# A change to a kernel

A Trainium2 kernel in raw Bass. Each change is traced through the code before it is run; then its result is given, and at the end why.

## The inputs

The reference program's inputs, by name, type and shape:

~~~text
x: float32 [625, 768]
src: int32 [10000]
dst: int32 [10000]
edge_type_4: int32 [10000]
L0_gnn_W1: float32 [4, 768, 768]
L0_gnn_root1: float32 [768, 768]
L0_gnn_b1: float32 [768]
L0_gnn_W2: float32 [4, 768, 768]
L0_gnn_root2: float32 [768, 768]
L0_gnn_b2: float32 [768]
L0_gnn_W3: float32 [4, 768, 768]
L0_gnn_root3: float32 [768, 768]
L0_gnn_b3: float32 [768]
L1_gnn_W1: float32 [768, 768]
L1_gnn_b1: float32 [768]
L1_gnn_W2: float32 [768, 768]
L1_gnn_b2: float32 [768]
L2_gnn_W1: float32 [768, 1024]
L2_gnn_a_src1: float32 [4, 256]
L2_gnn_a_dst1: float32 [4, 256]
L2_gnn_b1: float32 [1024]
L2_gnn_g1: float32 [1024]
L2_gnn_be1: float32 [1024]
L2_gnn_Wr1: float32 [768, 1024]
L2_gnn_br1: float32 [1024]
L2_gnn_W2: float32 [1024, 768]
L2_gnn_a_src2: float32 [1, 768]
L2_gnn_a_dst2: float32 [1, 768]
L2_gnn_b2: float32 [768]
L2_gnn_g2: float32 [768]
L2_gnn_be2: float32 [768]
L2_gnn_Wr2: float32 [1024, 768]
L2_gnn_br2: float32 [768]
L3_gnn_W1: float32 [768, 768]
L3_gnn_a_src1: float32 [8, 96]
L3_gnn_a_dst1: float32 [8, 96]
L3_gnn_b1: float32 [768]
L3_gnn_W2: float32 [768, 768]
L3_gnn_a_src2: float32 [1, 768]
L3_gnn_a_dst2: float32 [1, 768]
L3_gnn_b2: float32 [768]
~~~

## The kernel

This version passes the check below. Parts that the changes do not touch are left out, as marked.

~~~python
from contextlib import ExitStack
import concourse.bass as bass
from concourse import mybir
F32 = mybir.dt.float32
F32R = mybir.dt.float32r
BF16 = mybir.dt.bfloat16
FP16 = mybir.dt.float16
I32 = mybir.dt.int32
I16 = mybir.dt.int16
ALU = mybir.AluOpType
ACT = mybir.ActivationFunctionType
N = 625
D = 768
E = 10000
BP = 125
NB = N // BP
KC = D // 128
HW = 384
NREL = 4
RLAYERS = 3
PAIR_BASE = 4096
ET = E // BP
SWEEP = 27
CHUNKS = -(-ET // SWEEP)
ETP = SWEEP * CHUNKS
HID = 1024
HEADS2, C2 = 4, 256
HEADS3, C3 = 8, 96
WRING = 10
OH_RING = 3
RAW = 5
NEG = -1.0e30
LN_EPS = 1e-5
SLOPE = 0.2
L0_CHUNKS = 2 * KC * (NREL + 1)
PIECES1 = [(0, 384), (384, 384), (768, 256)]
PIECES = [(0, 384), (384, 384)]
K8 = HID // 128
def gemm_chunks(k, pieces):
    return k * len(pieces)
BASE_L1 = RLAYERS * L0_CHUNKS
BASE_L2 = BASE_L1 + 2 * gemm_chunks(KC, PIECES)
# ... lines 43 to 48 stand in the diff
class Attention:
    def __init__(self, before, heads, c, k, pieces, residual, chunk, loops):
        g = before
        self.index = g.index + 1 if g else 0
        self.heads, self.c, self.k, self.pieces, self.residual, self.chunk = heads, c, k, pieces, residual, chunk
        self.loops = loops
        self.w = c + 1
        if heads == 1:
            self.groups = [[(0, HW, HW + 1, 0)], [(0, 0, HW, 0)]]
        else:
            n = 512 // self.w
            n = max(i for i in range(1, n + 1) if heads % i == 0)
            self.groups = [[(h, h * self.w, self.w, (h - h0) * self.w) for h in range(h0, h0 + n)]
                           for h0 in range(0, heads, n)]
        self.per_group = len(self.groups[0])
        self.ring = 3 if self.index == 0 else 5
        self.gemm0 = g.gemm0 + len(g.banks) if g else 0
        self.head0 = g.head0 + g.heads if g else 0
        self.group0 = g.group0 + len(g.groups) if g else 0
        self.used0 = g.used0 + (g.heads * NB - len(g.groups) if g.heads > 1 else 0) if g else 0
        n = len(pieces)
        self.banks = [b % 8 for b in range(NB * n)] + (list(range(NB)) * n if residual else [])
        self.end = chunk + (2 if residual else 1) * n * k
# ... lines 72 to 80 stand in the diff
    def used_count(self, h, k):
        return self.used0 + h * NB + k + 1 - h // self.per_group
Q0 = Attention(None, HEADS2, C2, KC, PIECES1, True, BASE_L2, True)
Q1 = Attention(Q0, 1, D, K8, PIECES, True, BASE_L2B, True)
Q2 = Attention(Q1, HEADS3, C3, KC, PIECES, False, BASE_L3, False)
Q3 = Attention(Q2, 1, D, KC, PIECES, False, BASE_L3 + 2 * KC, False)
class Memory:
    def __init__(self, nc):
        base = (nc.sbuf_base + 63) // 64 * 64
        def at(name, shape, dt, offset):
            return nc.alloc_sbuf_tensor_at(name, shape, dt, offset=base + offset)
        self.ident = at("ident", [128, 128], F32, 0)
        self.ones = at("ones", [128, 16], F32, 512)
        small = 576
        wh = 2688
        wl = wh + WRING * HW * 4
        raw = wl + WRING * HW * 4
        x = raw + RAW * HW * 4
        xn = x + 30016
        ah = xn + D * NB * 4
        al = ah + 50016
        ci = al + 50016
        h = ci + 6272
        bias = h + 6144
        tail = bias + 9216
        assert base + tail + 4096 <= nc.sbuf_usable_end
        self.wh = at("w_hi", [128, WRING, HW], F32R, wh)
        self.wl = at("w_lo", [128, WRING, HW], F32R, wl)
        self.raw = at("w_raw", [128, RAW, HW], F32, raw)
        self.xh = at("xT_hi", [128, KC, N], F32R, x)
        self.xl = at("xT_lo", [128, KC, N], F32R, x + 15008)
        self.xn = at("x_nat", [128, NB, D], F32, xn)
        self.ah = at("adj_hi", [128, NREL, NB, N], F32R, ah)
        self.al = at("adj_lo", [128, NREL, NB, N], F32R, al)
# ... lines 115 to 128 left out
        self.typ_f = at("typ_f", [128, ETP], F32, edges + 1664)
        self.val_f = at("val_f", [128, ETP], F32, edges + 2016)
        self.tmp_f = at("tmp_f", [128, ETP], F32, edges + 2368)
        self.dstp_f = at("dst_of_pair", [128, 2, ETP], F32, edges + 2720)
        self.inv = [at(f"inv_degree{r}", [128, N], F32, ah + 39520 + 2528 * r) for r in range(NREL - 1)]
        self.inv.append(at("inv_degree3", [128, N], F32, tail))
        self.stats = at("ln_stats", [128, NB, 2, 6], F32, small)
        self.mv = at("ln_mean_var", [128, NB, 2], F32, small + 256)
        self.std = at("ln_std", [128, NB], F32, small + 320)
        self.dinv = at("gcn_dinv", [128, NB], F32, small + 384)
        self.deg = at("gcn_deg", [128, NB], F32, small + 448)
        self.xres = at("x_residual", [128, NB, D], F32, ah)
        self.ch = at("gcn_counts_hi", [128, NB, N], F32R, ah + 15360)
        self.cl = at("gcn_counts_lo", [128, NB, N], F32R, ah + 27904)
        self.cf = at("gcn_counts", [128, NB, N], F32, ah + 56416)
        self.bias1 = at("gcn_bias", [128, 2, D], F32, bias)
        self.diag = at("mask_diagonal", [128, BP], F32, ah + 68928)
        self.feat = at("features", [128, 1028 * NB], F32, ah + 15360)
        self.resid = at("residual_product", [128, NB, HID], F32, ah + 35936)
        self.prob = at("probs", [128, 5, N], F32, ah + 56416)
        self.score = at("scores", [128, 3, N], F32, ah + 68928)
        self.rows = at("score_rows", [128, 2, 2 * N], F32, ah + 76448)
        self.mask_loop = at("mask_loops", [128, NB, N], BF16, ah + 86464)
        self.mask_plain = at("mask_plain", [128, NB, N], BF16, ah + 92736)
        self.cnt_loop = at("counts_loops", [128, NB, N], I16, bias)
        self.par = [at("par0", [128, HID], F32, h), at("par1", [128, HID], F32, tail),
                    at("par2", [128, HID], F32, ah + 56416 + 7520), at("par3", [128, HID], F32, x + 40000)]
        self.par0b = at("par0b", [128, D], F32, h + 3072)
        self.xh8 = at("x8T_hi", [128, K8, N], F32R, x)
        self.xl8 = at("x8T_lo", [128, K8, N], F32R, x + 20000)
        cols = small + 512
        (self.al_src, self.al_dst, self.al_src2, self.al_max, self.row1, self.row2, self.al_sum) = (
            at(n, [128, NB, HEADS3], F32, cols + 160 * i) for i, n in enumerate(
                ("al_src", "al_dst", "al_src_slope", "al_max", "row_steep", "row_flat", "al_sum")))
# ... lines 163 to 168 stand in the diff
    with ctx:
        nc.disable_value_cache = True
        mem = Memory(nc)
        ps = ctx.enter_context(nc.psum_tensor("psum", [128, 8 * 512], F32))
        def sem(name):
            return ctx.enter_context(nc.semaphore(name))
        consts_ready = sem("consts_ready")
        edges_loaded = sem("edges_loaded")
        x_loaded = sem("x_loaded")
        bias_loaded = sem("bias_loaded")
        edges_ready = sem("edges_ready")
        onehot_ready = sem("onehot_ready")
        onehot_used = sem("onehot_used")
        sweep_done = sem("sweep_done")
        sweep_read = sem("sweep_read")
        decoded = sem("decoded")
        zeroed = sem("zeroed")
        ctot_begun = sem("ctot_begun")
        degree_done = sem("degree_done")
        inv_ready = sem("inv_ready")
        adj_scaled = sem("adj_scaled")
        adj_hi_ready = sem("adj_hi_ready")
        adj_lo_ready = sem("adj_lo_ready")
        raw_loaded = [sem(f"raw_loaded{i}") for i in range(RAW)]
        w_hi_ready = sem("w_hi_ready")
        w_lo_ready = sem("w_lo_ready")
        w_used = sem("w_used")
        pool_turn = sem("pool_turn")
        turned = sem("turned")
        xT_hi_ready = sem("xT_hi_ready")
        xT_lo_ready = sem("xT_lo_ready")
        h_done = sem("h_done")
        h_hi_ready = sem("h_hi_ready")
        h_lo_ready = sem("h_lo_ready")
# ... lines 203 to 207 left out
        stored = sem("stored")
# ... lines 209 to 213 left out
        loops_added = sem("loops_added")
        gcn_hi_ready = sem("gcn_hi_ready")
        gcn_lo_ready = sem("gcn_lo_ready")
        counts_kept = sem("counts_kept")
        gdeg_done = sem("gdeg_done")
        gdeg_ready = sem("gdeg_ready")
        gsqrt_ready = sem("gsqrt_ready")
        dinv_ready = sem("dinv_ready")
        UNITS = 2 * NB
        T_L1 = UNITS * (1 + RLAYERS)
        H_LAYER = 2 * NREL * NB
        H_L1 = RLAYERS * H_LAYER
        TAIL = N - 512
        SWEEP_BANKS = [(5, 512, N), (6, 512, N)] + [(m, 0, 512) for m in range(NB)]
        XRES_AT, BIAS1_AT = 175, 190
        MASK_HALVES = ((0, 3 * BP), (3 * BP, N))
        def bank(b, a=0, e=512, p=BP):
            return ps[0:p, b * 512 + a:b * 512 + e]
        def rows(t, m, a, e):
            return t[0:BP, m, a:e]
        def nodes(m):
            return slice(m * BP, (m + 1) * BP)
        def unit(k, m, i):
            return [(c, m) for c in range(i * (k // 2), (i + 1) * (k // 2))]
        def unit_out(t, u):
            return t[:, u[0][0]:u[-1][0] + 1, nodes(u[0][1])]
        def unit_in(b, u):
            return ps[:, b * 512:b * 512 + len(u) * BP].rearrange("p (c n) -> p c n", c=len(u))
        def unit_bank(m, i):
            return 5 + (2 * m + i) % 3
        block = ctx.enter_context(nc.Block())
        gemm_done = sem("gemm_done")
        gemm_read = sem("gemm_read")
        params_loaded = sem("params_loaded")
# ... lines 248 to 253 stand in the diff
        rows_read = sem("rows_read")
        exp_done = sem("exp_done")
        prob_ready = sem("prob_ready")
        prob_used = sem("prob_used")
        part_done = sem("part_done")
        part_read = sem("part_read")
        bias_added = sem("bias_added")
        mask_done = sem("mask_done")
        mask_read = sem("mask_read")
        layer_ready = sem("layer_ready")
        elu_in = sem("elu_in")
        elu_out = sem("elu_out")
        T_Q = [T_L1 + (1 + i) * UNITS for i in range(4)]
        def score_pieces(off):
            for m in range(NB):
                a, e = off + m * BP, off + (m + 1) * BP
                cut = -(-(a + 1) // 512) * 512
                for p, q in ((a, min(e, cut)), (cut, e)):
                    if q > p:
                        yield m, p, q, p - a, q - a
        def feat(q, m, h0=0, h1=None):
            v = mem.feat[0:BP, 0:NB * q.heads * q.w].rearrange("p (m h w) -> p m h w", m=NB, h=q.heads)
            return v[:, m, h0:q.heads if h1 is None else h1, 0:q.c]
        def feat_flat(q, m, a, e):
            v = mem.feat[0:BP, 0:NB * q.heads * q.w].rearrange("p (m n) -> p m n", m=NB)
            return v[:, m, a:e]
        def features_of(q, piece):
            a, width = piece
            h, out = a // q.c, []
            while h * q.c < a + width:
                p, e = max(a, h * q.c), min(a + width, (h + 1) * q.c)
                out.append((h, p - h * q.c, e - h * q.c, p - a))
                h += 1
# ... lines 287 to 296 left out
        def _(sp):
# ... lines 298 to 303 left out
            def load(c, slot, first=False):
                if not first:
# ... lines 306 to 308 left out
            for c in range(RAW):
                load(c, c, first=True)
# ... lines 311 to 328 left out
            for m in range(NB):
                sp.wait_ge(normed[5], m + 1)
                sp.dma_start(o[:, m, :], mem.xres[0:BP, m, :]).then_inc(stored, 16)
            sp.wait_ge(stored, 16 * NB)
        @block.gpsimd
        def _(pool):
# ... lines 335 to 344 left out
            def split(c, slot, raw_slot, turn, first=False):
                if not first:
# ... lines 347 to 353 left out
            for c in range(WRING):
                split(c, c, c % RAW, c // RAW + 1, first=True)
# ... lines 356 to 386 left out
        def _(act):
# ... lines 388 to 393 left out
            def read_sweep(done, free, s):
                for j, (b, a, e) in enumerate(SWEEP_BANKS):
# ... lines 396 to 404 left out
                    nc.scalar.activation(o, i, ACT.Copy).then_inc(sweep_read, 1)
            def h_hi(i, slot, scale=None):
                act.wait_ge(h_done, i + 1)
                if scale is None:
                    nc.scalar.activation(mem.hh[0:BP, slot, :], bank(5 + slot, 0, HW), ACT.Copy
                                         ).then_inc(h_hi_ready, 1)
                else:
                    nc.scalar.activation(mem.hh[0:BP, slot, :], bank(5 + slot, 0, HW), ACT.Copy, scale=scale
                                         ).then_inc(h_hi_ready, 1)
            for m in range(NB):
                turn_hi(0, KC, mem.xh, ACT.Copy, m)
# ... lines 416 to 420 left out
            nc.scalar.activation(mem.ctot[0:BP, :, :], mem.cnt[0:BP, 0, :, :], ACT.Copy).then_inc(ctot_begun, 1)
            def adjacency_hi(r, m):
                act.wait_ge(adj_scaled, r * NB + m + 1)
                nc.scalar.activation(mem.ah[0:BP, r, m, :], mem.cnt[0:BP, r, m, :], ACT.Copy).then_inc(adj_hi_ready, 1)
# ... lines 425 to 447 left out
            def norm(n, source, dest):
                def stage(m):
                    act.wait_ge(shift_ready[n], m + 1)
                    nc.scalar.activation(dest(m), source(m), ACT.Identity, bias=mem.shift[0:BP, m:m + 1],
                                         scale=mem.std[0:BP, m:m + 1]).then_inc(normed[n], 1)
                return stage
            def hi(t, k, dst, func=ACT.Copy):
# ... lines 455 to 459 left out
            def gcn_hi(m):
                if m == 0:
                    act.wait_ge(out_read, RLAYERS * 10)
                nc.scalar.activation(mem.ch[0:BP, m, :], mem.cf[0:BP, m, :], ACT.Copy).then_inc(gcn_hi_ready, 1)
# ... lines 464 to 476 left out
            def load_row(name, row, width):
                act.dma_start(row[0:BP, 0:width],
# ... lines 479 to 481 left out
            def split_hi(end):
                for c in range(chunks_split[0], min(end, NCHUNKS)):
                    act.wait_ge(raw_loaded[c % RAW], 16 * (c // RAW + 1))
                    act.wait_ge(w_used, c - WRING + 1)
                    nc.scalar.activation(mem.wh[:, c % WRING, :], mem.raw[:, c % RAW, :], ACT.Copy
                                         ).then_inc(w_hi_ready, 1)
                chunks_split[0] = max(chunks_split[0], min(end, NCHUNKS))
            def attention(q, later):
                n = len(q.pieces)
                flat = mem.flat[0 if q.index == 0 else 1]
                def read_rows(h):
                    act.wait_ge(rows_done, q.head0 + h + 1)
                    if h >= 2:
                        act.wait_ge(exp_done, 2 * (q.head0 + h - 1) * NB)
                    a = q.rows_col(h)
                    nc.scalar.activation(mem.rows[0:BP, h % 2, :], ps[0:BP, a:a + 2 * N], ACT.Copy
                                         ).then_inc(rows_read, 1)
                def exps(j):
                    h, k = j // NB, j % NB
                    if k == 0:
                        act.wait_ge(rows_read, q.head0 + h + 1)
                        act.wait_ge(cols_ready, q.head0 + h + 1)
                    if j >= 3:
                        act.wait_ge(prob_ready, q.head0 * NB + j - 2)
                    nc.scalar.activation(mem.score[0:BP, j % 3, :], mem.rows[0:BP, h % 2, 0:N], ACT.Exp,
                                         bias=mem.al_src[0:BP, k, h:h + 1]).then_inc(exp_done, 1)
                    if j >= 2:
                        act.wait_ge(top_ready, q.head0 * NB + j - 1)
                    nc.scalar.activation(flat[0:BP, j % 2, :], mem.rows[0:BP, h % 2, N:2 * N], ACT.Exp,
                                         bias=mem.al_src2[0:BP, k, h:h + 1]).then_inc(exp_done, 1)
                for g, bank_ in enumerate(q.banks):
                    piece, m = g // NB, g % NB
                    if m == (NB - 1 if piece == 0 else 0):
                        split_hi(q.chunk + (piece + 1) * q.k + 4)
                    act.wait_ge(gemm_done, q.gemm0 + g + 1)
                    a, width = q.pieces[piece % n]
                    b = bank(bank_, 0, width)
                    if piece >= n:
                        ins = nc.scalar.activation(mem.resid[0:BP, m, a:a + width], b, ACT.Copy)
                    elif a % q.c == 0 and width % q.c == 0:
                        ins = nc.scalar.activation(feat(q, m, a // q.c, (a + width) // q.c),
                                                   b.rearrange("p (h c) -> p h c", c=q.c), ACT.Copy)
                    else:
                        for h, p, e, off in features_of(q, (a, width)):
                            ins = nc.scalar.activation(feat_flat(q, m, h * q.w + p, h * q.w + e),
                                                       b[:, off:off + e - p], ACT.Copy)
                    ins.then_inc(gemm_read, 1)
                    if m == NB - 1 and piece == n:
                        act.wait_ge(al_ready, (q.head0 + q.heads) * 2 * NB)
                        for args in later:
                            load_row(*args)
                    if m == NB - 1 and (piece, q.index) in READ_ROWS:
                        read_rows(READ_ROWS[piece, q.index])
                    if q.residual and g == len(q.banks) - NB - 1:
                        for j in range(3):
# ... lines 537 to 547 stand in the diff
            act.wait_ge(out_done, RLAYERS * 10 + 4 * NB)
            for args in (("L2_gnn_a_src1", par[0], HID), ("L2_gnn_a_dst1", par[1], HID)):
                load_row(*args)
            in_steps((std(1), 0), (norm(1, x_nat, x_res), 1), (hi(T_Q[0], KC, mem.xh), 2))
            act.wait_ge(counts_kept, 1)
            for args in (("L2_gnn_be1", par[2], HID), ("L2_gnn_br1", par[3], HID)):
                load_row(*args)
            attention(Q0, [("L2_gnn_b1", par[0], HID), ("L2_gnn_g1", par[1], HID)])
            in_steps((std(2), 0), (norm(2, lambda m: feat(Q0, m), lambda m: feat(Q0, m)), 1),
                     (hi(T_Q[1], K8, mem.xh8), 3))
            act.wait_ge(layer_ready, NB)
            act.wait_ge(bias_added, NB)
            for args in (("L2_gnn_a_src2", par[0], D), ("L2_gnn_a_dst2", mem.par0b, D),
                         ("L2_gnn_b2", par[1], D), ("L2_gnn_br2", par[3], D)):
                load_row(*args)
            attention(Q1, [("L2_gnn_g2", par[0], D), ("L2_gnn_be2", mem.par0b, D)])
            def q1_out(m):
                return feat_flat(Q1, m, 0, D)
            in_steps((std(3), 0), (norm(3, q1_out, q1_out), 1), (std(4), 2), (norm(4, q1_out, x_res), 3),
                     (hi(T_Q[2], KC, mem.xh), 4))
            for args in (("L3_gnn_a_src1", par[0], D), ("L3_gnn_a_dst1", mem.par0b, D), ("L3_gnn_b1", par[1], D)):
                load_row(*args)
            attention(Q2, [])
            def elu_exp(m):
                act.wait_ge(part_read, (Q2.group0 + 1) * NB + m + 1)
                nc.scalar.activation(mem.feat[0:BP, m * D:(m + 1) * D], mem.resid[0:BP, m, 0:D], ACT.Exp
                                     ).then_inc(elu_out, 1)
            in_steps((elu_exp, 0), (hi(T_Q[3], KC, mem.xh), 2))
            for args in (("L3_gnn_a_src2", par[0], D), ("L3_gnn_a_dst2", mem.par0b, D), ("L3_gnn_b2", par[1], D)):
                load_row(*args)
            attention(Q3, [])
            in_steps((std(5), 0), (norm(5, x_nat, x_res), 1))
        @block.vector
        def _(dve):
# ... lines 582 to 653 left out
            for r in range(NREL):
                dve.wait_ge(degree_done, r + 1)
                nc.vector.tensor_scalar(mem.inv[r][0:BP, :], ps[0:BP, r * 1024:r * 1024 + N], 1.0, None, ALU.max
# ... lines 657 to 661 left out
            def scale(r, m):
# ... lines 663 to 672 left out
            for m in range(NB):
                scale(0, m)
# ... lines 675 to 678 left out
            def h_lo(i, slot, scale=None):
                dve.wait_ge(h_hi_ready, i + 1)
                o, p, h = mem.hl[0:BP, slot, :], bank(5 + slot, 0, HW), mem.hh[0:BP, slot, :].bitcast(F32)
                if scale is None:
                    nc.vector.tensor_tensor(o, p, h, ALU.subtract).then_inc(h_lo_ready, 1)
                else:
                    nc.vector.scalar_tensor_tensor(o, p, scale, h, ALU.mult, ALU.subtract).then_inc(h_lo_ready, 1)
# ... lines 686 to 723 left out
            for i in range(H_LAYER // 2):
# ... lines 725 to 728 left out
                for r, m in waiting:
                    scale(r, m)
# ... lines 731 to 779 left out
            def masks(n):
# ... lines 781 to 785 left out
                row = bank(7, 0, e - a)
                nc.vector.tensor_scalar(mem.mask_loop[0:BP, m, a:e], row, 0.0, NEG, ALU.is_equal, ALU.mult)
                ins = nc.vector.tensor_scalar(mem.mask_plain[0:BP, m, a:e], row, 0.0, NEG, ALU.is_equal, ALU.mult)
                if a <= m * BP < e:
                    link(ins)
                    link(nc.vector.tensor_tensor(mem.diag[0:BP, :], row[:, m * BP - a:m * BP - a + BP],
# ... lines 792 to 816 left out
                    elif layer == 0:
                        in_steps((lambda m: gcn_sums(0, 1, m, mem.bias1[0:BP, 0, HW:D]), 0),
                                 (lo(T_L1, relu=True), 2))
            def gcn_out(m):
                n = gcn_sums(1, 1, m, x_res(m, HW))
                dve.wait_ge(out_read, n)
                link(stat(m, 1, x_nat(m, HW)))
                var(1, m)
                if m == NB - 1:
                    nc.vector.tensor_copy(mem.cnt_loop[0:BP, :, :], mem.cf[0:BP, :, :]).then_inc(counts_kept, 1)
            in_steps((gcn_out, 0), (shift(1), 1), (lo(T_Q[0]), 3))
            def attention(q, bias, src_row, dst_row, dest, first, all_rows, tail):
                P0 = q.head0 * NB
                mask = mem.mask_loop if q.loops else mem.mask_plain
                cnt = mem.cnt_loop if q.loops else mem.ctot
                flat = mem.flat[0 if q.index == 0 else 1]
                v = mem.feat[0:BP, 0:NB * q.heads * q.w].rearrange("p (h w) -> p h w", w=q.w)
                link(nc.vector.memset(v[:, :, q.c:q.w], 1.0))
                dve.wait_ge(params_loaded, 16 * first)
                scratch = mem.prob[0:BP, 0:3, :].rearrange("p a n -> p (a n)")
                def head_scores(h):
                    last_piece = next(i for i, (a, w) in enumerate(q.pieces) if (h + 1) * q.c <= a + w)
                    for m in range(NB):
                        dve.wait_ge(gemm_read, q.gemm0 + last_piece * NB + m + 1)
                        for j, row, o in ((0, src_row, mem.al_src), (1, dst_row, mem.al_dst)):
                            done = 2 * ((q.head0 + h) * NB + m) + j
                            if 2 * (h * NB + m) + j >= 2:
                                dve.wait_ge(al_ready, done - 1)
                            nc.vector.tensor_tensor_reduce(
                                out=scratch[:, done % 2 * D:done % 2 * D + q.c],
                                in0=feat_flat(q, m, h * q.w, h * q.w + q.c),
                                in1=row[0:BP, h * q.c:(h + 1) * q.c], scale=1.0, scalar=0.0, op0=ALU.mult,
                                op1=ALU.add, accum_out=o[0:BP, m, h:h + 1]).then_inc(al_ready, 1)
                    dve.wait_ge(al_ready, (q.head0 + h + 1) * 2 * NB)
# ... lines 851 to 863 stand in the diff
                    dve.wait_ge(max_done, (q.head0 + h + 1) * NB)
                    u, m_, d = mem.al_sum[0:BP, :, h], mem.al_max[0:BP, :, h], mem.al_dst[0:BP, :, h]
                    link(nc.vector.tensor_tensor(u, m_, d, ALU.add))
                    link(nc.vector.scalar_tensor_tensor(m_, u, SLOPE, u, ALU.mult, ALU.max))
                    nc.vector.tensor_tensor(mem.row1[0:BP, :, h], d, m_, ALU.subtract)
                    nc.vector.scalar_tensor_tensor(mem.row2[0:BP, :, h], d, SLOPE, m_, ALU.mult, ALU.subtract
                                                   ).then_inc(cols_ready, 1)
                def probs(j):
                    dve.wait_ge(top_ready, P0 + j + 1)
                    if j >= q.ring:
                        h, k = (j - q.ring) // NB, (j - q.ring) % NB
                        if k == NB - 1 and (h + 1) % q.per_group == 0:
                            dve.wait_ge(part_done, (q.group0 + h // q.per_group + 1) * NB)
                        else:
                            dve.wait_ge(prob_used, q.used_count(h, k))
                    nc.vector.scalar_tensor_tensor(mem.prob[0:BP, j % q.ring, :], mem.score[0:BP, j % 3, :], 1.0,
                                                   cnt[0:BP, j % NB, :], ALU.min, ALU.mult).then_inc(prob_ready, 1)
                def tops(j):
                    dve.wait_ge(exp_done, 2 * (P0 + j + 1))
                    t = mem.score[0:BP, j % 3, :]
                    nc.vector.scalar_tensor_tensor(t, t, 1.0, flat[0:BP, j % 2, :], ALU.min, ALU.max
                                                   ).then_inc(top_ready, 1)
                def inverse_sums(i):
                    h, a, width, off = q.groups[i][0]
                    dve.wait_ge(part_done, (q.group0 + i + 1) * NB)
                    if a + width == (h + 1) * q.w:
                        n = q.per_group
                        z = ps[0:BP, 0:NB * 512].rearrange("p (m n) -> p m n", m=NB)[:, :, width - 1::q.w][:, :, 0:n]
                        link(nc.vector.tensor_scalar(mem.z[0:BP, :, 0:n], z, 1e-16, None, ALU.add))
                        link(nc.vector.reciprocal(mem.z[0:BP, :, 0:n], mem.z[0:BP, :, 0:n]))
                def read_group(i, m):
                    for j, (h, a, width, off) in enumerate(q.groups[i]):
                        if a + width == (h + 1) * q.w:
                            width -= 1
                        b0 = a - h * (q.w - q.c)
                        ins = nc.vector.scalar_tensor_tensor(dest(m, a, b0, width), bank(m, off, off + width),
                                                             mem.z[0:BP, m, j:j + 1], bias(m, b0, width),
                                                             ALU.mult, ALU.add)
                    ins.then_inc(part_read, 1)
                for h in range(q.half):
                    head_scores(h)
                for h in range(q.first):
                    for m in range(NB):
                        largest(h, m)
                    columns(h)
                    if h == 0:
                        for other in range(q.half, q.heads):
                            head_scores(other)
                dve.wait_ge(params_loaded, 16 * all_rows)
                tops(0)
                for j in range(q.heads * NB):
                    h, k = j // NB, j % NB
                    if j + 1 < q.heads * NB and k < NB - 1:
                        tops(j + 1)
                    if k == 1 and h and h % q.per_group == 0:
                        inverse_sums(h // q.per_group - 1)
                        for m in range(NB):
# ... lines 921 to 930 stand in the diff
                for i in range(q.heads // q.per_group - 1, len(q.groups)):
                    inverse_sums(i)
                    if i < len(q.groups) - 1:
                        for m in range(NB):
                            read_group(i, m)
                last = len(q.groups) - 1
                def out(m):
                    read_group(last, m)
                    dve.wait_ge(part_read, (q.group0 + last) * NB + m + 1)
                in_steps((out, 0), *tail)
            def in_place(q):
                return lambda m, a, b0, width: feat_flat(q, m, a, a + width)
            def row_of(t):
                return lambda m, b0, width: t[0:BP, b0:b0 + width]
            def by_heads(row):
                return row[0:BP, 0:HID].rearrange("p (h c) -> p h c", h=HEADS2)
            def q0_stats(m):
                stat(m, 0, feat(Q0, m, 0, 2))
                link(stat(m, 1, feat(Q0, m, 2, 4)))
                var(2, m)
            def q0_out(m):
                t = feat(Q0, m)
                dve.wait_ge(normed[2], m + 1)
                link(nc.vector.tensor_tensor(t, t, by_heads(mem.par[1]), ALU.mult))
                link(nc.vector.tensor_tensor(t, t, by_heads(mem.par[2]), ALU.add))
                dve.wait_ge(bias_added, m + 1)
                nc.vector.scalar_tensor_tensor(t, t, 0.0, by_heads(mem.resid[:, m, :]), ALU.max, ALU.add
                                               ).then_inc(layer_ready, 1)
            attention(Q0, row_of(mem.par[0]), mem.par[0], mem.par[1], in_place(Q0), 4, 6,
                      [(q0_stats, 0), (shift(2), 1), (q0_out, 2), (lo(T_Q[1], K8), 3)])
            def q1_stats(n):
                def stage(m):
                    stat(m, 0, feat_flat(Q1, m, 0, HW))
                    link(stat(m, 1, feat_flat(Q1, m, HW, D)))
# ... lines 965 to 995 left out
        def _(pe):
            def of(t):
                return lambda m, c: t[0:BP, m, c * 128:(c + 1) * 128]
            def turn(k, column, u0, m):
                for i in range(2):
# ... lines 1001 to 1003 left out
                    for j, (c, _) in enumerate(unit(k, m, i)):
                        ins = nc.tensor.transpose(ps[:, b + j * BP:b + (j + 1) * BP], column(m, c),
# ... lines 1006 to 1048 left out
            with pe.Fori(0, CHUNKS) as c:
                for p in range(2):
                    for t in range(SWEEP):
                        slot = (p * SWEEP + t) % OH_RING
                        pe.wait_ge(onehot_ready, c * (2 * SWEEP) + (p * SWEEP + t + 1))
                        first, last = t == 0, t == SWEEP - 1
                        for j, (b, a, e) in enumerate(SWEEP_BANKS):
                            if first:
                                pe.wait_ge(sweep_read, c * 14 + p * (j + 1) + 1)
                            ms = range(4) if b == 5 else [4] if b == 6 else [b]
                            for m in ms:
                                o = bank(b, m % 4 * TAIL, m % 4 * TAIL + TAIL) if b >= 5 else bank(b)
                                ins = nc.tensor.matmul(o, mem.oh_src[0:BP, slot, nodes(m)], mem.oh_dst[0:BP, slot, a:e],
                                                       start=first and (b != 5 or m == 0), stop=last,
# ... lines 1063 to 1069 left out
            for m in range(NB):
                pe.wait_ge(decoded, CHUNKS * 40 + 4 * (m + 1) + 1)
                for r in range(NREL):
                    for a, e in ((0, 512), (512, N)):
                        ins = nc.tensor.matmul(ps[0:BP, r * 1024 + a:r * 1024 + e], ones, mem.cnt[0:BP, r, m, a:e],
# ... lines 1075 to 1083 left out
            def relations(l, f):
# ... lines 1085 to 1093 left out
                for i in range(H_LAYER // 2):
# ... lines 1095 to 1098 left out
                    k0 = KC * (1 + r)
                    gemm_block(bank(5 + n % 2, 0, HW), mem.xh, mem.xl, s, KC, c + k0, static + k0, HW, True
# ... lines 1101 to 1166 left out
            def attention(q, xh, xl, u0, turn_block):
# ... lines 1168 to 1178 left out
                    for m in range(NB):
                        g = piece * NB + m
                        if j == 0 and q.free_count(g):
                            pe.wait_ge(gemm_read, q.free_count(g))
                        o, h, l = bank(q.banks[g], 0, width), xh[:, j, nodes(m)], xl[:, j, nodes(m)]
                        ins = nc.tensor.matmul(o, h, wl, start=(j == 0), stop=False, skip_group_check=True)
                        if owed[0]:
                            ins.then_inc(w_used, 1)
                            owed[0] = False
                        nc.tensor.matmul(o, l, wh, start=False, stop=False, skip_group_check=True)
                        ins = nc.tensor.matmul(o, h, wh, start=False, stop=(j == q.k - 1), skip_group_check=True)
                        if j == q.k - 1:
                            ins.then_inc(gemm_done, 1)
                        elif m == NB - 1:
                            ins.then_inc(w_used, 1)
                    if j == q.k - 1:
                        owed[0] = True
                def broadcast_row(t, h, off):
                    for m, p, e, a, z in score_pieces(off):
                        ins = nc.tensor.matmul(ps[0:BP, p:e], t[0:BP, m, h:h + 1].to_broadcast([BP, BP]),
                                               mem.ident[0:BP, a:z], start=True, stop=True)
                        if owed[0] and m == 0:
                            ins.then_inc(w_used, 1)
                            owed[0] = False
                    return ins
                def max_row(h):
                    pe.wait_ge(al_ready, (q.head0 + h + 1) * 2 * NB)
                    if h:
                        pe.wait_ge(rows_read, q.head0 + h)
                    elif q.index == 2:
                        pe.wait_ge(gemm_read, q.gemm0 + NB)
                    else:
                        pe.wait_ge(gemm_read, q.gemm0 + NB * n)
                    if h == 1:
# ... lines 1213 to 1218 stand in the diff
                in_steps((turn_block, 0), (first_piece, 2))
                owed[0] = True
                for step in range((len(q.banks) // NB - 1) * q.k):
                    if step in q.max_at:
                        max_row(q.max_at[step])
                    if step in q.rows_at:
                        rows_of(q.rows_at[step])
                    chunk_step(1 + step // q.k, step % q.k)
                for h in range(q.first):
                    if h not in q.max_at.values():
                        max_row(h)
# ... lines 1230 to 1235 stand in the diff
                    for m in range(NB):
                        if k == 0 and off == 0 and group:
                            pe.wait_ge(part_read, (q.group0 + group - 1) * NB + m + 1)
                        ins = nc.tensor.matmul(bank(m, off, off + width), mem.prob[0:BP, j % q.ring, nodes(m)],
                                               feat_flat(q, k, a, a + width), start=(k == 0 and off == 0),
                                               stop=(k == NB - 1), skip_group_check=True)
                        if owed[0]:
                            ins.then_inc(w_used, 1)
                            owed[0] = False
                        elif last:
                            ins.then_inc(part_done, 1)
                    if used and not last:
# ... lines 1248 to 1258 stand in the diff
                    for k in range(NB):
                        sum_block(1, *q.groups[1][0], k, False)
            attention(Q0, mem.xh, mem.xl, T_Q[0], turn_normed(1, T_Q[0]))
            def turn_q0(m):
                pe.wait_ge(layer_ready, m + 1)
                turn(K8, lambda m, c: feat_flat(Q0, m, c // 2 * Q0.w + c % 2 * 128,
                                                c // 2 * Q0.w + c % 2 * 128 + 128), T_Q[1], m)
            attention(Q1, mem.xh8, mem.xl8, T_Q[1], turn_q0)
            attention(Q2, mem.xh, mem.xl, T_Q[2], turn_normed(4, T_Q[2]))
            def turn_q2(m):
                pe.wait_ge(layer_ready, NB + m + 1)
                turn(KC, of(mem.resid), T_Q[3], m)
            attention(Q3, mem.xh, mem.xl, T_Q[3], turn_q2)
def lay_chunks(mats):
    import numpy as np
    out = []
    for w, pieces in mats:
        for a, width in pieces:
            for k in range(w.shape[0] // 128):
                c = np.zeros((128, HW), w.dtype)
                c[:, :width] = w[k * 128:(k + 1) * 128, a:a + width]
                out.append(c)
    return out
def weight_stream(i):
    import numpy as np
    chunks = []
    for layer in "123":
        w, root = i["L0_gnn_W" + layer], i["L0_gnn_root" + layer]
        for piece in PIECES:
            for m in [root] + [w[r] for r in range(NREL)]:
                chunks += lay_chunks([(m, [piece])])
    for n in ("L1_gnn_W1", "L1_gnn_W2"):
        chunks += lay_chunks([(i[n], PIECES)])
    for n in ("L2_gnn_W1", "L2_gnn_Wr1"):
# ... lines 1293 to 1322 left out
~~~

## The check

Each version is built for the chip and then run in the instruction-level simulator with its race detector on. The run must end, and the outputs must be finite and agree with the reference within bounds. A version can fail by a data race, a semaphore race, a deadlock, NaN or inf, wrong values, a read of memory that it has not written, or a refusal by the build. The simulator fills memory that was never written with NaN and refuses most reads of bytes that still belong to an earlier tile.

## Change 1, to the kernel above

~~~diff
--- before.py
+++ after.py
@@ -43,6 +43,7 @@
 BASE_L2B = BASE_L2 + 2 * gemm_chunks(KC, PIECES1)
 BASE_L3 = BASE_L2B + 2 * gemm_chunks(K8, PIECES)
 NCHUNKS = BASE_L3 + 2 * gemm_chunks(KC, PIECES)
+KR, KL = 3, 1
 READ_ROWS = {(3, 0): 0, (4, 0): 1, (2, 1): 0}
 ACT_SPLITS = (BASE_L2 + WRING - 1) // WRING * WRING
 AHEAD = WRING - 1
@@ -72,9 +73,12 @@
         self.max_at = {0: {15: 0, 22: 1}, 1: {11: 0}, 2: {3: 0}}.get(self.index, {})
         self.rows_at = {0: {19: 0, 26: 1}, 1: {17: 0}, 2: {5: 0}}.get(self.index, {})
         self.first = min(heads, 2)
+        self.stored = self.index == 2
         self.half = heads // 2 if self.index == 2 else heads
     def rows_col(self, h):
         return 2 * 512 if self.index == 2 and h == 0 else 5 * 512
+    def max_count(self, h):
+        return (self.head0 + h + 1) - (HEADS3 - 2 if self.index == 3 else 0)
     def free_count(self, i):
         last = [j for j in range(i) if self.banks[j] == self.banks[i]]
         return self.gemm0 + last[-1] + 1 if last else 0
@@ -163,6 +167,7 @@
         self.z = at("z", [128, NB, 4], F32, cols + 160 * 7)
         self.shift = at("ln_shift", [128, NB], F32, cols + 160 * 7 + 96)
         self.flat = [at("flat0", [128, 2, N], F32, x + 30016), at("flat1", [128, 2, N], F32, ah + 30912)]
+        self.al_rows = at("al_rows", [128, HEADS3 - 2, N], F32, x + 30016)
         self.max_scratch = at("max_scratch", [128, N], F32, bias + 6272)
 def program(nc, x, src, dst, etype, weights, rgcn_bias, gcn_bias, vec, out):
     ctx = ExitStack()
@@ -248,6 +253,8 @@
         al_ready = sem("al_ready")
         max_row_done = sem("max_row_done")
         max_done = sem("max_done")
+        al_row_done = sem("al_row_done")
+        al_row_stored = sem("al_row_stored")
         top_ready = sem("top_ready")
         cols_ready = sem("cols_ready")
         rows_done = sem("rows_done")
@@ -537,11 +544,19 @@
                             exps(j)
                 if not q.residual:
                     read_rows(0)
-                for j in range(3 if q.residual else 0, q.heads * NB):
+                if q.stored:
+                    exps(0)
+                    exps(1)
+                    for h in range(q.first, q.heads):
+                        act.wait_ge(al_row_done, h - q.first + 1)
+                        a = h % 2 * 1024
+                        nc.scalar.activation(mem.al_rows[0:BP, h - q.first, :], ps[0:BP, a:a + N], ACT.Copy
+                                             ).then_inc(al_row_stored, 1)
+                for j in range(3 if q.residual else 2 if q.stored else 0, q.heads * NB):
                     h, k = j // NB, j % NB
                     split_hi(min(chunks_split[0] + 2, q.end + AHEAD))
                     exps(j)
-                    if k == 3 and h + 1 < q.heads and h + 1 not in q.rows_at.values():
+                    if k == (KR if q.stored else 3) and h + 1 < q.heads and h + 1 not in q.rows_at.values():
                         read_rows(h + 1)
                 split_hi(q.end + AHEAD)
             par = mem.par
@@ -851,13 +866,18 @@
                     link(nc.vector.tensor_scalar(mem.al_src2[0:BP, :, h], mem.al_src[0:BP, :, h], SLOPE, None,
                                                  ALU.mult))
                 def largest(h, m):
-                    if m == 0:
-                        dve.wait_ge(max_row_done, q.head0 + h + 1)
+                    if q.stored and h >= q.first:
+                        row = mem.al_rows[0:BP, h - q.first, :]
+                        dve.wait_ge(al_row_stored, h - q.first + 1)
+                    else:
+                        row = ps[0:BP, q.rows_col(h):q.rows_col(h) + N]
+                        if m == 0:
+                            dve.wait_ge(max_row_done, q.max_count(h))
                     done = (q.head0 + h) * NB + m
                     if h or m:
                         dve.wait_ge(max_done, done)
                     nc.vector.tensor_tensor_reduce(
-                        out=mem.max_scratch[0:BP, :], in0=ps[0:BP, q.rows_col(h):q.rows_col(h) + N], in1=mask[0:BP, m, :], scale=1.0,
+                        out=mem.max_scratch[0:BP, :], in0=row, in1=mask[0:BP, m, :], scale=1.0,
                         scalar=-3.0e38, op0=ALU.add, op1=ALU.max, accum_out=mem.al_max[0:BP, m, h:h + 1]
                     ).then_inc(max_done, 1)
                 def columns(h):
@@ -921,10 +941,11 @@
                             read_group(h // q.per_group - 1, m)
                     probs(j)
                     if q.first <= h + 2 < q.heads:
-                        if k in (3, 4):
-                            for m in ((0, 1, 2), (3, 4))[k - 3]:
+                        k0 = KL if q.stored else 3
+                        if k in (k0, k0 + 1):
+                            for m in ((0, 1, 2), (3, 4))[k - k0]:
                                 largest(h + 2, m)
-                        if k == 4:
+                        if k == k0 + 1:
                             columns(h + 2)
                     if j + 1 < q.heads * NB and k == NB - 1:
                         tops(j + 1)
@@ -1213,6 +1234,8 @@
                         pe.wait_ge(gemm_read, q.gemm0 + NB * n)
                     broadcast_row(mem.al_src, h, q.rows_col(h)).then_inc(max_row_done, 1)
                 def rows_of(h):
+                    if q.stored and h:
+                        pe.wait_ge(rows_read, q.head0 + h)
                     pe.wait_ge(cols_ready, q.head0 + h + 1)
                     broadcast_row(mem.row1, h, q.rows_col(h))
                     broadcast_row(mem.row2, h, q.rows_col(h) + N).then_inc(rows_done, 1)
@@ -1230,6 +1253,14 @@
                     if h == 0 and h not in q.rows_at.values():
                         rows_of(h)
                 pe.wait_ge(gemm_read, q.gemm0 + len(q.banks))
+                if q.stored:
+                    pe.wait_ge(rows_read, q.head0 + 1)
+                    for h in range(q.first, q.heads):
+                        pe.wait_ge(al_ready, (q.head0 + h + 1) * 2 * NB)
+                        if h >= q.first + 2:
+                            pe.wait_ge(al_row_stored, h - q.first - 1)
+                        broadcast_row(mem.al_src, h, h % 2 * 1024).then_inc(al_row_done, 1)
+                    pe.wait_ge(al_row_stored, q.heads - q.first)
                 def sum_block(group, h, a, width, off, k, used):
                     j = h * NB + k
                     last = k == NB - 1 and (h, a, width, off) == q.groups[group][-1]
@@ -1248,11 +1279,14 @@
                         ins.then_inc(prob_used, 1)
                 for h in range(q.heads):
                     group = h // q.per_group
-                    if h + 1 < q.heads and h + 1 not in q.rows_at.values():
+                    if h + 1 < q.heads and h + 1 not in q.rows_at.values() and (h == 0 or not q.stored):
                         rows_of(h + 1)
                     for k in range(NB):
                         if k == 3 and q.first <= h + 2 < q.heads:
-                            max_row(h + 2)
+                            if q.stored:
+                                rows_of(h + 2)
+                            else:
+                                max_row(h + 2)
                         pe.wait_ge(prob_ready, (q.head0 + h) * NB + k + 1)
                         sum_block(group, *q.groups[group][h % q.per_group], k, q.heads > 1)
                 if q.heads == 1:
~~~

### Trace

1. Hunks in order.
 - Constants `KR, KL = 3, 1`.
 - `Attention`: `stored` is true for Q2 only; `max_count(h)` is new.
 - `Memory`: `al_rows`, [128, 6, 625] F32 at `x + 30016`.
 - Semaphores `al_row_done` and `al_row_stored`.
 - ACT: for Q2, `exps(0)`, `exps(1)`, six PSUM copies into `al_rows`, then the loop from j=2; `read_rows` at k==KR.
 - DVE `largest`: for Q2 and h>=2 the row comes from `al_rows`; other heads wait on `max_count`.
 - DVE main loop: `largest`/`columns` of h+2 move to k=1,2 for Q2.
 - PE `rows_of`: extra wait on `rows_read` for Q2, h>=1.
 - PE: six broadcasts into columns 0 or 1024 of PSUM before the sums.
 - PE loop: `rows_of(1)` at h=0, `rows_of(h+2)` at k=3, no later `max_row` in Q2.

2. Q2 shape. heads 8, c 96, w 97; 512//97 = 5, the largest divisor of 8 not above 5 is 4, so two groups of four heads; `first` 2, `half` 4, ring 5. `head0` is 4+1 = 5. The gemm banks are 0..7, 0, 1. `rows_col(0)` is 1024 (banks 2 to 4); the others use 2560 (banks 5 to 7).

3. Does `al_rows` overlay live bytes? It takes 6*2500 = 15000 bytes, x+30016 to x+45016. `xn` starts at x+30016 and is 15360 long, so the buffer lies inside `x_nat` and ends before `ah`. `xl` ends at x+15008+15000 = x+30008, below it. Others there are `flat0` (Q0 only, since Q2 takes `flat[1]`), `xl8` (x+20000 to x+40000, Q1's gemm) and `par3` (x+40000 to x+44096). Q1's gemm is behind ACT's `gemm_done` waits. Q2 loads `par[0]`, `par0b` and `par[1]`, not `par3`. Who reads `par3` last in Q1 is in left-out lines; the printed `wait_ge(bias_added, m + 1)` in `q0_out` shows the pattern, with the later ACT norms depending on that DVE output. `x_nat` was already overwritten in part by `flat0` and `par3` in Q0 and Q1, so it does not survive whole to Q2. It is the source of `norm(5, x_nat, x_res)` after Q3, and must be rewritten by then whatever Q2 does. No live value is visible.

4. Max-row counts. `max_row` now runs four times in Q0, once in Q1, twice in Q2 (h=0 via `max_at`, h=1 after the gemm) and once in Q3. `max_count` gives 6 and 7 for Q2 and 13+0+1-6 = 8 for Q3; increments so far are 4+1+2+1 = 8. They match.

5. PE's new block. After `max_row(1)`, PE waits `gemm_read` for all ten banks, then `rows_read >= 6`, which is `read_rows(0)`. Banks 0 and 1 last held gemm pieces 8 and 9, read by ACT. Banks 2 to 4 held the rows of head 0, read by ACT; DVE's earlier read of the head-0 max row there is ordered by `cols_ready` in `rows_of(0)`. h=2 writes columns 0..624, h=3 writes 1024..1648; the last node block splits at 512 and at 1536, so no matmul crosses a bank. h=4 waits `al_row_stored >= 1` (h=2 copied), h=5 waits 2, h=7 waits 4. Meanwhile ACT reads one bank pair while PE writes the other, and DVE reads banks 5 and 6 for `largest(1)`. No two engines share a bank; the Trainium skill's PSUM page makes a shared bank and quadrant the collision condition. PE then waits for 6 before `sum_block` opens banks 0 to 4.

6. Are the operands complete? `broadcast_row(mem.al_src, h, ...)` waits `al_ready >= (5+h+1)*10`. DVE makes heads 0..3, then `largest(0)`, `columns(0)`, heads 4..7. Those need `gemm_read`, a free `al_ready`, and `max_row(0)`, all before PE reaches the block. The `owed` increment was taken by `max_row(1)`'s first matmul, so the new broadcasts put only `al_row_done` on their last one.

7. ACT's first trips. `read_rows(0)`, `exps(0)` waits `rows_read` 6 and `cols_ready` 6; `exps(1)` waits nothing from DVE's tops. The copies then wait `al_row_done` 1..6. Could `exps(2)` placed after the copies starve DVE? DVE needs `exps(0)` for `tops(0)`, `exps(1)` for `tops(1)`, and `exps(2)` only for `tops(2)` at j=1. The copies depend on PE, which depends on `al_ready` increments issued before `tops(0)`. No cycle. `exps(2)` then waits `top_ready` for `tops(0)`. Two calls of `split_hi` are dropped, but `split_hi(q.end + AHEAD)` remains and 38 loop trips still allow 76 chunks; w_used for the last chunk came from `max_row(1)`.

8. Head 0 by hand. PE: `rows_of(1)` waits `rows_read` 6, `cols_ready` 7 (after `largest(1)`, so banks 5 and 6 are free), and sums k=0..2. DVE: j=0 tops(1), probs(0); j=1 tops(2), probs(1), largest(2, 0..2); j=2 tops(3), probs(2), largest(2, 3..4), `columns(2)` giving `cols_ready` 8. `tops(3)` needs `exps(3)`, which needs `prob_ready` for probs(0) and `top_ready` for tops(1): both earlier. ACT after `exps(3)` does `read_rows(1)`, waiting `rows_done` 7 from `rows_of(1)`. PE at k=3 does `rows_of(2)`, waiting `rows_read` 7 and `cols_ready` 8. All met without PE's sum 3. The columns of bank 5 to 7 are overwritten only after `read_rows(1)`.

9. Middle and last. Head 4 at k=0: PE waits `part_read` for group 0. DVE supplies it at j=21 before `probs(21)`, after `tops(22)`; `exps(22)` needs `prob_ready` through probs(19), and `part_done` came at head 3's end. `probs(20)` waits `used_count` of entry 15, already summed. Then largest(6) at k=1,2, and PE's `rows_of(6)` at k=3 waits `rows_read` 11, which is `read_rows(5)` at ACT's trip (4,3). That read waits `rows_done` 11 from `rows_of(5)`, issued in head 3. Head 5 issues `rows_of(7)`; heads 6 and 7 issue none. `rows_done` rises once per head in order, so ACT's counts stay right. ACT's rows slot h%2 is rewritten after exps of head h-2 (`exp_done` wait).

10. DVE read of `al_rows`: `largest(h+2)` waits `al_row_stored >= h+1`, the copy of its own row. Head 7 reads index 5, count 6. Both inputs, F32 row and BF16 mask, are SBUF tensors starting at partition 0, so the held-start hazard does not arise. The Copy writes F32 from F32, so the maxima keep their values. `columns` waits `max_done` for all five before using `al_max`.

11. Semaphore order: `al_row_done` is raised by PE alone and `al_row_stored` by ACT alone, each monotonic. Two new semaphores is a small growth.

12. Weighing: the riskiest new access is PE writing banks 0 to 3 just before the sums. `pe.wait_ge(rows_read, q.head0 + 1)`, the stored count of h-q.first-1 and the final wait for six close it. The overlay on `x_nat` is the remaining doubt, since its other users stand partly in left-out lines. The forecast is a pass.

Verdict before the run: it passes the check (chance of passing: 88 in 100).

### Result

The version passed the check.

## Why change 1 passed

A near version failed with a data race:

~~~text
RaceCondition: Single-core race (core 0)
READ(al_rows_117) without proper synchronization with prior op WRITE(al_rows_117) which is Activation instruction #563, but this READ is only synchronized with Activation instructions through #562.
Prior Instruction I-2047 : ACT Activation wait:S[al_row_done]>=1 out=[dt.float32@al_rows_117_set:[[3750, 125], [1, 625]]] in=[dt.float32@psum_set:[[4096, 125], [1, 625]], 0, 1, 0] func=ActivationFunctionType.Copy  update:S[al_row_stored]++1
[cut]
~~~

From that version to this one:

~~~diff
--- before.py
+++ after.py
@@ -44,5 +44,5 @@
 BASE_L3 = BASE_L2B + 2 * gemm_chunks(K8, PIECES)
 NCHUNKS = BASE_L3 + 2 * gemm_chunks(KC, PIECES)
-KR, KL = 1, 0
+KR, KL = 3, 1
 READ_ROWS = {(3, 0): 0, (4, 0): 1, (2, 1): 0}
 ACT_SPLITS = (BASE_L2 + WRING - 1) // WRING * WRING
@@ -869,4 +869,5 @@
                     if q.stored and h >= q.first:
                         row = mem.al_rows[0:BP, h - q.first, :]
+                        dve.wait_ge(al_row_stored, h - q.first + 1)
                     else:
                         row = ps[0:BP, q.rows_col(h):q.rows_col(h) + N]
~~~

The place that could most easily break is DVE reading `al_rows` before ACT has copied the row out of PSUM. In `largest`, `dve.wait_ge(al_row_stored, h - q.first + 1)` orders it: head 2 waits for 1, head 7 for 6, and ACT alone raises that semaphore, once per copy.

The near version lacks that wait and has `KL = 0`. Its message names the write: an ACT Copy waiting `al_row_done` for 1, so head 2's row. The unsynchronised read is likely `largest(2, 0)`. With `KL = 0` it stands at j=0, after `tops(1)`, whose wait is `exp_done` 2*(25+2) = 54. That covers `exps(1)`, issued just before the copies; #562 is likely its second Exp and #563 the first copy.

Both differing hunks bear on this. With `KL = 1` the read comes at j=1, after `tops(2)` has waited for `exp_done` 56, and `exps(2)` follows all six copies on ACT's queue. That order would likely cover the read by itself (not run); the explicit wait makes it independent of `KL`.

The rule, from the message: a read must be synchronised with the Activation instruction that wrote its bytes.

On a chip. No chip run of this version is shown, and a pass in the simulator leaves that open.

The trace in hindsight. The forecast was right. Step 10 decided it, naming the `al_row_stored` wait and its counts. Step 12 ranks the PE writes to banks 0 to 3 as riskiest, whereas the near run broke at step 10's read. The trace did not note that `tops(2)` also stands between the copies and `largest(2, 0)` when `KL` is 1. Step 3 rested on left-out lines for the last reader of `par3` and the rewriting of `x_nat`; the pass settles that overlay for the simulator. The recounted numbers hold: `max_count` 8 for Q3, 38 loop trips, and `rows_read` 11 for `rows_of(6)`.

To carry over. When a row is staged through a new SBUF buffer, check that its reader waits on the copy's own semaphore. If it leans on the count of another compute instruction of the copying engine instead, check that the counted instruction is issued after the copy, especially when the read moves to an earlier loop trip.
